# A change to a kernel

A Trainium2 kernel in raw Bass. Each change is traced through the code before it is run; then its result is given, and at the end why.

## The inputs

From the reference program:

~~~python
kernel_name = 'mk_cond_resid_d2_seqx_r4_ebd33e'
_drawn_inputs = setup_inputs
def setup_inputs(seed: int=0):
    np.random.seed(seed)
    _w = jnp.asarray
    def _rec_inputs():
        import jax
        import jax.numpy as jnp
        _rk = jax.random.key(seed)
        x = 7.22e-05 + 1 * jax.random.normal(jax.random.fold_in(_rk, 1), (8, 512, 256), jnp.float32)
        _lenS = 512 - jax.random.randint(jax.random.fold_in(_rk, 7), (8,), 0, max(1, 512 // 4) + 1, jnp.int32)
        _lenS2 = 512 - jax.random.randint(jax.random.fold_in(_rk, 8), (8,), 0, max(1, 512 // 4) + 1, jnp.int32)
        cond_8 = jax.random.uniform(jax.random.fold_in(_rk, 11), (8, 8), jnp.float32, 0.0, 0.999837)
        return (x, cond_8)
    x, cond_8 = _rec_inputs()
    def _L0_cond_setup():
        import jax, jax.numpy as jnp
        import numpy as np
        key = jax.random.key(seed)
        k1, k2, k3, k4, k5 = jax.random.split(key, 5)
        B, N, T, O, G = (32, 64, 256, 256, 8)
        x = jax.random.normal(k1, (B, N, T), dtype=jnp.float32)
        y = jax.random.uniform(k2, (B, G), dtype=jnp.float32)
        weight = jax.random.normal(k3, (G, O, T), dtype=jnp.float32) * (1.0 / np.sqrt(T))
        mask = jax.random.uniform(k4, (O, T), dtype=jnp.float32)
        bias = jax.random.normal(k5, (O,), dtype=jnp.float32)
        return {'x': x, 'y': y, 'weight': weight, 'mask': mask, 'bias': bias}
    _L0_cond_all = _L0_cond_setup()
    _L0_cond_in = {k: v for k, v in _L0_cond_all.items() if k in ('weight', 'mask', 'bias')}
    del _L0_cond_all
    def _L1_cond_setup():
        import jax, jax.numpy as jnp
        import numpy as np
        R = 16
        ALPHA = 32.0
        SCALING = ALPHA / R
        key = jax.random.key(seed)
        ks = jax.random.split(key, 6)
        B, T, C, O, E = (16, 375, 256, 256, 8)
        x = jax.random.normal(ks[0], (B, T, C), dtype=jnp.float32)
        w = jax.random.uniform(ks[1], (B, E), dtype=jnp.float32)
        W_base = jax.random.normal(ks[2], (O, C), dtype=jnp.float32) * 0.02
        b_base = jax.random.normal(ks[3], (O,), dtype=jnp.float32) * 0.02
        As = jax.random.normal(ks[4], (E, R, C), dtype=jnp.float32) * 0.02
        Bs = jax.random.normal(ks[5], (E, O, R), dtype=jnp.float32) * 0.02
        return {'x': x, 'w': w, 'W_base': W_base, 'b_base': b_base, 'As': As, 'Bs': Bs}
    _L1_cond_all = _L1_cond_setup()
    _L1_cond_in = {k: v for k, v in _L1_cond_all.items() if k in ('W_base', 'b_base', 'As', 'Bs')}
    del _L1_cond_all
    return {'x': x, 'cond_8': cond_8, 'L0_cond_weight': _L0_cond_in['weight'], 'L0_cond_mask': _L0_cond_in['mask'], 'L0_cond_bias': _L0_cond_in['bias'], 'L1_cond_W_base': _L1_cond_in['W_base'], 'L1_cond_b_base': _L1_cond_in['b_base'], 'L1_cond_As': _L1_cond_in['As'], 'L1_cond_Bs': _L1_cond_in['Bs']}
def setup_inputs(seed=0):
    import zlib
    import numpy as np
    out = dict(_drawn_inputs(seed))
    spreads = {}
    factors = {'L1_cond_b_base': 5.545}
    for name, (base, spread) in spreads.items():
        noise = np.random.default_rng([zlib.crc32(name.encode()), seed]).standard_normal(out[name].shape)
        drawn = base * np.exp(spread * noise) if base else spread * noise
        out[name] = jnp.asarray(drawn.astype(out[name].dtype))
    for name, factor in factors.items():
        out[name] = (out[name] * factor).astype(out[name].dtype)
    return out
~~~

## The kernel

This version passes the check below. Lines that stand in the diff are not repeated here, as marked.

~~~python
# ... lines 1 to 10 stand in the diff
    NB, _, XW = xT.shape
# ... lines 12 to 27 stand in the diff
        def pb(name, shape):
# ... lines 29 to 48 stand in the diff
        B_hi = sb("B_hi", [P, C], f32r)
# ... lines 50 to 118 stand in the diff
                if b >= 2:
                    pool.wait_ge(merge_mm, b - 1)
                pool.tensor_tensor(W0_lo[:, b % 2], W0[:, b], W0_hi[:, b % 2].bitcast(f32),
                                   ALU.subtract).then_inc(w0lo_done, 1)
            def m_lo(b):
                pool.wait_ge(mhi_done, b + 1)
                if b >= 2:
# ... lines 126 to 155 stand in the diff
            def m_hi(b):
                act.wait_ge(m_done, b + 1)
# ... lines 158 to 286 stand in the diff
                    pe.wait_ge(blo_done, 1)
                if b >= 2:
                    pe.wait_ge(w1_done, b - 1)
                for j in range(NT):
                    cols = slice(j * P, (j + 1) * P)
# ... lines 292 to 362 stand in the diff
    import concourse.bacc as bacc
    from concourse.bass_utils import run_bass_kernel_spmd
    P = 128
    x, cond, weight, mask, bias0, base, bias1, As, Bs = (
        np.asarray(a) for a in (x, cond_8, L0_cond_weight, L0_cond_mask, L0_cond_bias,
                                L1_cond_W_base, L1_cond_b_base, L1_cond_As, L1_cond_Bs))
    NB, TOK, C = x.shape
    G = weight.shape[0]
    NT = C // P
    TB = P // G
# ... lines 373 to 388 stand in the diff
    outT = nc.dram_tensor("outT_dram", (NB, NT, P, TOK), f32, kind="ExternalOutput").ap()
    conditional_residual_kernel(nc, *args, outT)
    r = run_bass_kernel_spmd(nc, [{f"{n}_dram": a for n, a in arrays.items()}], core_ids=[0])
    got = np.asarray(r.results[0]["outT_dram"])
    return np.ascontiguousarray(got.reshape(NB, C, TOK).transpose(0, 2, 1))
~~~

## The check

Each version is built for the chip and then run in the instruction-level simulator with its race detector on. The run must end, and the outputs must be finite and agree with the reference within bounds. A version can fail by a data race, a semaphore race, a deadlock, NaN or inf, wrong values, a read of memory that it has not written, or a refusal by the build. The simulator fills memory that was never written with NaN and refuses most reads of bytes that still belong to an earlier tile.

## Change 1, to the kernel above

~~~diff
--- before.py
+++ after.py
@@ -1,10 +1,11 @@
 import concourse.bass as bass
 from concourse import mybir
 from contextlib import ExitStack
-def conditional_residual_kernel(nc: bass.Bass, experts: bass.AP, small: bass.AP, mix: bass.AP,
-                                base: bass.AP, mask: bass.AP, xT: bass.AP, outT: bass.AP):
+def conditional_residual_kernel(nc: bass.Bass, packs: bass.AP, lora_in: bass.AP, base: bass.AP,
+                                first_lora: bass.AP, xT: bass.AP, outT: bass.AP):
     f32 = mybir.dt.float32
     f32r = mybir.dt.float32r
+    bf16 = mybir.dt.bfloat16
     ALU = mybir.AluOpType
     ACT = mybir.ActivationFunctionType
     P = 128
@@ -12,16 +13,22 @@
     NT = 2
     TOK = XW // NT
     C = base.shape[1] // NT
+    H = P
     NG = 8
     TB = P // NG
-    NK = C // TB
-    KPD = 4
-    NL = NK // KPD
-    SLOTS = NL * NT
+    KQ = 2
+    TQ = KQ * TB
+    NQ = C // TQ
+    MIXW = P
+    EXPW = KQ * C
+    PACKW = EXPW + NT * TQ
     SCALING = 32.0 / 16
-    OW, OB0, OB1, OAT, OA, OBT = 0, NB, NB + NT, NB + 2 * NT, NB + 2 * NT + C, NB + 2 * NT + 2 * C
-    SMALL = small.shape[1]
-    assert SMALL == OBT + C
+    LEAD = 4
+    XBUF = 4
+    W1BUF = 4
+    WARM = 10
+    assert packs.shape[1] == MIXW + NQ * PACKW
+    OB0, OB1, OA, OBT = NB, NB + NT, NB + 2 * NT, NB + 2 * NT + C
     with ExitStack() as ctx:
         def sb(name, shape, dt=f32):
             return ctx.enter_context(nc.sbuf_tensor(name, shape, dt))
@@ -29,20 +36,23 @@
             return ctx.enter_context(nc.psum_tensor(name, shape, f32))
         def sem(name):
             return ctx.enter_context(nc.semaphore(name))
-        small_sb = sb("small_sb", [P, SMALL])
-        cond_er = small_sb[:, OW:OW + NB]
-        bias0 = small_sb[:, OB0:OB0 + NT]
-        bias1 = small_sb[:, OB1:OB1 + NT]
-        A_t = small_sb[:, OAT:OAT + C].rearrange("p (j e) -> p j e", j=NT)
-        A_er = small_sb[:, OA:OA + C]
-        B_er = small_sb[:, OBT:OBT + C]
-        mix_sb = sb("mix_sb", [P, P])
+        packs_sb = sb("packs_sb", [P, MIXW + NQ * PACKW])
+        mix = packs_sb[:, 0:MIXW]
+        def pack(q):
+            at = MIXW + q * PACKW
+            return (packs_sb[:, at:at + EXPW].rearrange("p (k c) -> p k c", k=KQ),
+                    packs_sb[:, at + EXPW:at + PACKW].rearrange("p (j t) -> p j t", j=NT))
+        lora_sb = sb("lora_sb", [P, OBT + C])
+        cond_er = lora_sb[:, 0:NB]
+        bias0 = lora_sb[:, OB0:OB0 + NT]
+        bias1 = lora_sb[:, OB1:OB1 + NT]
+        A_er = lora_sb[:, OA:OA + C]
+        B_er = lora_sb[:, OBT:OBT + C]
         base_sb = sb("base_sb", [P, NT, C])
-        mask_sb = sb("mask_sb", [P, NT, C])
-        experts_sb = sb("experts_sb", [P, NK, C])
+        A_t = sb("A_t", [P, NT, P])
         x_sb = sb("x_sb", [P, NB, NT, TOK])
+        warm = sb("warm", [P, 512], bf16)
         ident = sb("ident", [P, P])
-        gate2 = sb("gate2", [P, NB])
         bias0_rep = sb("bias0_rep", [P, NT, NB])
         low_bias = sb("low_bias", [P, NB])
         bias_sb = sb("bias_sb", [P, NT, NB])
@@ -50,69 +60,86 @@
         B_lo = sb("B_lo", [P, C], f32r)
         A_hi = sb("A_hi", [P, 2, C], f32r)
         A_lo = sb("A_lo", [P, 2, C], f32r)
-        W1 = sb("W1", [P, NB, NT, C])
-        W1_hi = sb("W1_hi", [P, NB, NT, C], f32r)
-        W1_lo = sb("W1_lo", [P, NB, NT, C], f32r)
+        W1 = sb("W1", [P, W1BUF, NT, C])
+        W1_hi = sb("W1_hi", [P, W1BUF, NT, C], f32r)
+        W1_lo = sb("W1_lo", [P, W1BUF, NT, C], f32r)
         W0 = sb("W0", [P, NB, NT, C])
         W0_hi = sb("W0_hi", [P, 2, NT, C], f32r)
         W0_lo = sb("W0_lo", [P, 2, NT, C], f32r)
         M = sb("M", [P, 2, NT, C])
         M_hi = sb("M_hi", [P, 2, NT, C], f32r)
         M_lo = sb("M_lo", [P, 2, NT, C], f32r)
-        x_hi = sb("x_hi", [P, 2, NT, TOK], f32r)
-        x_lo = sb("x_lo", [P, 2, NT, TOK], f32r)
+        x_hi = sb("x_hi", [P, XBUF, NT, TOK], f32r)
+        x_lo = sb("x_lo", [P, XBUF, NT, TOK], f32r)
         out_sb = sb("out_sb", [P, 2, NT, TOK])
-        ps_out = [[pb(f"ps_out{i}{j}", [P, TOK]) for j in range(NT)] for i in range(2)]
+        ps_out = [pb(f"ps_out{i}", [P, TOK]) for i in range(2 * NT)]
         ps_merge = [pb(f"ps_merge{i}", [P, NT, C]) for i in range(2)]
         ps_lora = [pb(f"ps_lora{i}", [P, NT, C]) for i in range(2)]
-        ps_mix = ps_out[0]
-        ps_bias = ps_out[1][0]
-        small_in, mix_in, base_in, mask_in = sem("small_in"), sem("mix_in"), sem("base_in"), sem("mask_in")
-        experts_in = [sem(f"experts_in{i}") for i in range(NL)]
+        ps_mix = ps_out
+        ps_last = ps_lora[0][:, 0, :]
+        ps_low = ps_out[3][:, 0:1]
+        ps_bias = ps_out[3][:, 64:64 + NT * NB].rearrange("p (j b) -> p j b", j=NT)
+        mix_in, lora_arrived, base_in, first_lora_in = sem("mix_in"), sem("lora_arrived"), sem("base_in"), sem("first_lora_in")
+        pack_in = [sem(f"pack_in{q}") for q in range(NQ)]
         x_in = [sem(f"x_in{b}") for b in range(NB)]
-        ident_zero, ident_done = sem("ident_zero"), sem("ident_done")
-        gate_done, base_done, rep_done = sem("gate_done"), sem("base_done"), sem("rep_done")
-        u_done, low_done, bias_mm, bias_done = sem("u_done"), sem("low_done"), sem("bias_mm"), sem("bias_done")
-        bhi_done, blo_done = sem("bhi_done"), sem("blo_done")
+        warm_set, ident_zero, ident_done = sem("warm_set"), sem("ident_zero"), sem("ident_done")
+        base_done, rep_done, low_mm, low_done = sem("base_done"), sem("rep_done"), sem("low_mm"), sem("low_done")
+        bias_mm, bias_done, bhi_done, blo_done = sem("bias_mm"), sem("bias_done"), sem("bhi_done"), sem("blo_done")
         ahi_done, alo_done = sem("ahi_done"), sem("alo_done")
         lora_mm, w1_done, w1hi_done, w1lo_done = sem("lora_mm"), sem("w1_done"), sem("w1hi_done"), sem("w1lo_done")
         mix_mm, w0_done, w0hi_done, w0lo_done = sem("mix_mm"), sem("w0_done"), sem("w0hi_done"), sem("w0lo_done")
+        w0hi_first, w0lo_first, w0lo_second = sem("w0hi_first"), sem("w0lo_first"), sem("w0lo_second")
+        mlo_first = sem("mlo_first")
         merge_mm, m_done, mhi_done, mlo_done = sem("merge_mm"), sem("m_done"), sem("mhi_done"), sem("mlo_done")
         xhi_done, xlo_done = sem("xhi_done"), sem("xlo_done")
         apply_mm = sem("apply_mm")
-        out0_done, out1_done = sem("out0_done"), sem("out1_done")
+        out_done = [sem(f"out_done{j}") for j in range(NT)]
+        last_done = sem("last_done")
         stored = [[sem(f"stored{i}{j}") for j in range(NT)] for i in range(2)]
         block = ctx.enter_context(nc.Block())
         @block.sync
         def _(sp):
-            sp.dma_start(small_sb[:, :], small).then_inc(small_in, 16)
+            def load_pack(q):
+                at = MIXW + q * PACKW
+                sp.dma_start(packs_sb[:, at:at + PACKW], packs[:, at:at + PACKW]).then_inc(pack_in[q], 16)
+            head = MIXW + C
+            sp.dma_start(packs_sb[:, 0:head], packs[:, 0:head]).then_inc(mix_in, 16)
+            sp.dma_start(packs_sb[:, head:MIXW + PACKW], packs[:, head:MIXW + PACKW]).then_inc(pack_in[0], 16)
+            sp.dma_start(lora_sb[:, :], lora_in).then_inc(lora_arrived, 16)
+            load_pack(1)
+            load_pack(2)
             sp.dma_start(base_sb[:, :, :], base.rearrange("p (j o) -> p j o", j=NT)).then_inc(base_in, 16)
-            sp.dma_start(mix_sb[:, :], mix).then_inc(mix_in, 16)
-            for i in range(NL):
-                sp.dma_start(experts_sb[:, i * KPD:(i + 1) * KPD, :],
-                             experts[:, i * KPD:(i + 1) * KPD, :]).then_inc(experts_in[i], 16)
-                if i == 0:
-                    sp.dma_start(mask_sb[:, :, :], mask.rearrange("p (j o) -> p j o", j=NT)).then_inc(mask_in, 16)
+            for q in range(3, NQ):
+                load_pack(q)
             for b in range(NB):
                 sp.dma_start(x_sb[:, b], xT[b].rearrange("p (j n) -> p j n", j=NT)).then_inc(x_in[b], 16)
+                if b == 0:
+                    sp.dma_start(A_t[:, :, :], first_lora.rearrange("p (j e) -> p j e", j=NT)).then_inc(first_lora_in, 16)
             for b in range(NB):
-                for j, ready in enumerate((out0_done, out1_done)):
-                    sp.wait_ge(ready, b + 1)
-                    sp.dma_start(outT[b, j], out_sb[:, b % 2, j, :]).then_inc(stored[b % 2][j], 16)
+                for j in range(NT):
+                    if b < NB - 1 or j < NT - 1:
+                        sp.wait_ge(out_done[j], b + 1)
+                        sp.dma_start(outT[b, j], out_sb[:, b % 2, j, :]).then_inc(stored[b % 2][j], 16)
+            sp.wait_ge(last_done, 1)
+            sp.dma_start(outT[NB - 1, 1, :, 0:TOK // 2],
+                         out_sb[:, 1, 1, 0:TOK // 2]).then_inc(stored[1][1], 16)
+            sp.wait_ge(out_done[1], NB)
+            sp.dma_start(outT[NB - 1, 1, :, TOK // 2:TOK],
+                         out_sb[:, 1, 1, TOK // 2:TOK]).then_inc(stored[1][1], 16)
             for i in range(2):
                 for j in range(NT):
-                    sp.wait_ge(stored[i][j], 16 * (NB // 2))
+                    sp.wait_ge(stored[i][j], 16 * (NB // 2 + (i == 1 and j == 1)))
         @block.gpsimd
         def _(pool):
             pool.memset(ident[:, :], 0.0).then_inc(ident_zero, 1)
             pool.wait_ge(ident_zero, 1)
             pool.affine_select(out=ident[:, :], in_=ident[:, :], compare_op=ALU.not_equal, fill=1.0,
                                base=0, pattern=[[-1, P]], channel_multiplier=1).then_inc(ident_done, 1)
-            pool.wait_ge(bhi_done, 1)
-            pool.tensor_tensor(B_lo[:, :], B_er, B_hi[:, :].bitcast(f32), ALU.subtract).then_inc(blo_done, 1)
             def w1_lo(b):
                 pool.wait_ge(w1hi_done, b + 1)
-                pool.tensor_tensor(W1_lo[:, b], W1[:, b], W1_hi[:, b].bitcast(f32),
+                if b >= W1BUF:
+                    pool.wait_ge(merge_mm, b - W1BUF + 1)
+                pool.tensor_tensor(W1_lo[:, b % W1BUF], W1[:, b % W1BUF], W1_hi[:, b % W1BUF].bitcast(f32),
                                    ALU.subtract).then_inc(w1lo_done, 1)
             def w0_lo(b):
                 pool.wait_ge(w0hi_done, b + 1)
@@ -126,30 +153,34 @@
                     pool.wait_ge(apply_mm, 2 * (b - 1))
                 pool.tensor_tensor(M_lo[:, b % 2], M[:, b % 2], M_hi[:, b % 2].bitcast(f32),
                                    ALU.subtract).then_inc(mlo_done, 1)
+            w1_lo(0)
+            pool.wait_ge(w0hi_first, 1)
+            pool.tensor_tensor(W0_lo[:, 0, :, 0:H], W0[:, 0, :, 0:H], W0_hi[:, 0, :, 0:H].bitcast(f32),
+                               ALU.subtract).then_inc(w0lo_first, 1)
+            w1_lo(1)
+            w0_lo(1)
+            w1_lo(2)
+            w1_lo(3)
             for b in range(NB):
-                w1_lo(b)
-            w0_lo(0)
-            w0_lo(1)
-            for b in range(NB):
-                m_lo(b)
-                if b + 2 < NB:
+                if 2 <= b + 2 < NB:
                     w0_lo(b + 2)
+                if 4 <= b + 3 < NB:
+                    w1_lo(b + 3)
+                if b + 1 < NB:
+                    m_lo(b + 1)
         @block.scalar
         def _(act):
-            act.wait_ge(small_in, 16)
-            nc.scalar.activation(B_hi[:, :], B_er, ACT.Copy).then_inc(bhi_done, 1)
-            act.wait_ge(gate_done, 1)
             def a_hi(b):
                 if b >= 2:
                     act.wait_ge(lora_mm, b - 1)
                 nc.scalar.activation(A_hi[:, b % 2], A_er, ACT.Copy,
-                                     scale=gate2[:, b:b + 1]).then_inc(ahi_done, 1)
+                                     scale=cond_er[:, b:b + 1]).then_inc(ahi_done, 1)
             def w1_hi(b):
                 act.wait_ge(w1_done, b + 1)
-                nc.scalar.activation(W1_hi[:, b], W1[:, b], ACT.Copy).then_inc(w1hi_done, 1)
+                if b >= W1BUF:
+                    act.wait_ge(merge_mm, b - W1BUF + 1)
+                nc.scalar.activation(W1_hi[:, b % W1BUF], W1[:, b % W1BUF], ACT.Copy).then_inc(w1hi_done, 1)
             def w0_hi(b):
-                if b == 0:
-                    act.wait_ge(w0_done, SLOTS)
                 if b >= 2:
                     act.wait_ge(merge_mm, b - 1)
                 nc.scalar.activation(W0_hi[:, b % 2], W0[:, b], ACT.Copy).then_inc(w0hi_done, 1)
@@ -158,129 +189,169 @@
                 if b >= 2:
                     act.wait_ge(apply_mm, 2 * (b - 1))
                 nc.scalar.activation(M_hi[:, b % 2], M[:, b % 2], ACT.Copy).then_inc(mhi_done, 1)
-            def x_hi_(b):
+            def split_x_hi(b):
                 act.wait_ge(x_in[b], 16)
-                if b >= 2:
-                    act.wait_ge(apply_mm, 2 * (b - 1))
-                nc.scalar.activation(x_hi[:, b % 2], x_sb[:, b], ACT.Copy).then_inc(xhi_done, 1)
+                if b >= XBUF:
+                    act.wait_ge(apply_mm, 2 * (b - XBUF + 1))
+                nc.scalar.activation(x_hi[:, b % XBUF], x_sb[:, b], ACT.Copy).then_inc(xhi_done, 1)
             def out0(b):
                 act.wait_ge(apply_mm, 2 * b + 1)
                 if b == 0:
                     act.wait_ge(bias_done, 1)
                 if b >= 2:
                     act.wait_ge(stored[b % 2][0], 16 * (b // 2))
-                nc.scalar.activation(out_sb[:, b % 2, 0, :], ps_out[b % 2][0][:, :], ACT.Identity,
-                                     bias=bias_sb[:, 0, b:b + 1]).then_inc(out0_done, 1)
+                nc.scalar.activation(out_sb[:, b % 2, 0, :], ps_out[b % 2 * NT][:, :], ACT.Identity,
+                                     bias=bias_sb[:, 0, b:b + 1]).then_inc(out_done[0], 1)
+            act.wait_ge(lora_arrived, 16)
             a_hi(0)
+            nc.scalar.activation(B_hi[:, :], B_er, ACT.Copy, scale=SCALING).then_inc(bhi_done, 1)
             a_hi(1)
+            w1_hi(0)
+            a_hi(2)
+            act.wait_ge(w0_done, NQ // 2)
+            nc.scalar.activation(W0_hi[:, 0, :, 0:H], W0[:, 0, :, 0:H], ACT.Copy).then_inc(w0hi_first, 1)
+            w1_hi(1)
+            a_hi(3)
+            w1_hi(2)
+            split_x_hi(0)
+            act.wait_ge(w0_done, NQ)
+            nc.scalar.activation(W0_hi[:, 0, :, H:C], W0[:, 0, :, H:C], ACT.Copy).then_inc(w0hi_done, 1)
+            w0_hi(1)
+            w1_hi(3)
+            m_hi(0)
+            split_x_hi(1)
+            w0_hi(2)
+            split_x_hi(2)
             for b in range(NB):
-                w1_hi(b)
-                if b + 2 < NB:
-                    a_hi(b + 2)
-            w0_hi(0)
-            w0_hi(1)
-            x_hi_(0)
-            x_hi_(1)
-            for b in range(NB):
-                m_hi(b)
-                if b + 2 < NB:
-                    w0_hi(b + 2)
-                if b >= 1:
-                    out0(b - 1)
-                    if b + 1 < NB:
-                        x_hi_(b + 1)
-            out0(NB - 1)
+                if 4 <= b + 3 < NB:
+                    w1_hi(b + 3)
+                if b + 4 < NB:
+                    a_hi(b + 4)
+                if b + 1 < NB:
+                    m_hi(b + 1)
+                if b + 3 < NB:
+                    split_x_hi(b + 3)
+                out0(b)
+                if b + 3 < NB:
+                    w0_hi(b + 3)
+            b = NB - 1
+            act.wait_ge(apply_mm, 2 * b + 2)
+            act.wait_ge(stored[b % 2][1], 16 * (b // 2))
+            nc.scalar.activation(out_sb[:, b % 2, 1, 0:TOK // 2], ps_out[b % 2 * NT + 1][:, 0:TOK // 2], ACT.Identity,
+                                 bias=bias_sb[:, 1, b:b + 1]).then_inc(last_done, 1)
         @block.vector
         def _(dve):
-            dve.wait_ge(small_in, 16)
-            nc.vector.tensor_scalar(gate2[:, :], cond_er, SCALING, None, ALU.mult).then_inc(gate_done, 1)
-            for j in range(NT):
-                last = nc.vector.tensor_copy(bias0_rep[:, j, :], bias0[:, j:j + 1].to_broadcast([P, NB]))
-            last.then_inc(rep_done, 1)
-            dve.wait_ge(gate_done, 1)
+            nc.vector.memset(warm[:, :], 0.0).then_inc(warm_set, 1)
             def a_lo(b):
                 dve.wait_ge(ahi_done, b + 1)
                 if b >= 2:
                     dve.wait_ge(lora_mm, b - 1)
-                nc.vector.scalar_tensor_tensor(out=A_lo[:, b % 2], in0=A_er, scalar=gate2[:, b:b + 1],
+                nc.vector.scalar_tensor_tensor(out=A_lo[:, b % 2], in0=A_er, scalar=cond_er[:, b:b + 1],
                                                in1=A_hi[:, b % 2].bitcast(f32),
                                                op0=ALU.mult, op1=ALU.subtract).then_inc(alo_done, 1)
             def w1(b):
                 dve.wait_ge(lora_mm, b + 1)
-                nc.vector.tensor_tensor(W1[:, b], ps_lora[b % 2][:, :, :], base_sb[:, :, :],
+                if b >= W1BUF:
+                    dve.wait_ge(m_done, b - W1BUF + 1)
+                    dve.wait_ge(w1lo_done, b - W1BUF + 1)
+                nc.vector.tensor_tensor(W1[:, b % W1BUF], ps_lora[b % 2][:, :, :], base_sb[:, :, :],
                                         ALU.add).then_inc(w1_done, 1)
-            def w0(s):
-                j, i = s % NT, s // NT
-                dve.wait_ge(mix_mm, s + 1)
-                if s == 0:
-                    dve.wait_ge(mask_in, 16)
-                m = mask_sb[:, j, i * KPD * TB:(i + 1) * KPD * TB].rearrange("p (k t) -> p k t", t=TB)
+            def w0(q):
+                dve.wait_ge(mix_mm, q + 1)
+                dve.wait_ge(pack_in[q], 16)
+                ts = slice(q * TQ, (q + 1) * TQ)
                 nc.vector.tensor_tensor(
-                    W0[:, :, j, i * KPD * TB:(i + 1) * KPD * TB].rearrange("p b (k t) -> p k b t", t=TB),
-                    ps_mix[s % 2][:, :].rearrange("p (k b t) -> p k b t", k=KPD, t=TB),
-                    m.unsqueeze(2).to_broadcast([P, KPD, NB, TB]),
+                    W0[:, :, :, ts].rearrange("p b j t -> p j b t"),
+                    ps_mix[q % 4][:, :].rearrange("p (j b t) -> p j b t", j=NT, t=TQ),
+                    pack(q)[1].unsqueeze(2).to_broadcast([P, NT, NB, TQ]),
                     ALU.mult).then_inc(w0_done, 1)
-            def x_lo_(b):
+            def split_x_lo(b):
                 dve.wait_ge(xhi_done, b + 1)
-                if b >= 2:
-                    dve.wait_ge(apply_mm, 2 * (b - 1))
-                nc.vector.tensor_tensor(x_lo[:, b % 2], x_sb[:, b], x_hi[:, b % 2].bitcast(f32),
+                if b >= XBUF:
+                    dve.wait_ge(apply_mm, 2 * (b - XBUF + 1))
+                nc.vector.tensor_tensor(x_lo[:, b % XBUF], x_sb[:, b], x_hi[:, b % XBUF].bitcast(f32),
                                         ALU.subtract).then_inc(xlo_done, 1)
             def m(b):
                 dve.wait_ge(merge_mm, b + 1)
-                if b >= 2:
-                    dve.wait_ge(mlo_done, b - 1)
-                nc.vector.tensor_tensor(M[:, b % 2], ps_merge[b % 2][:, :, :], W1[:, b],
+                if b == 2:
+                    dve.wait_ge(mlo_first, 1)
+                if b >= 3:
+                    dve.wait_ge(mlo_done, b - 2)
+                nc.vector.tensor_tensor(M[:, b % 2], ps_merge[b % 2][:, :, :], W1[:, b % W1BUF],
                                         ALU.add).then_inc(m_done, 1)
             def out1(b):
                 dve.wait_ge(apply_mm, 2 * b + 2)
                 if b >= 2:
                     dve.wait_ge(stored[b % 2][1], 16 * (b // 2))
-                nc.vector.tensor_scalar(out_sb[:, b % 2, 1, :], ps_out[b % 2][1][:, :],
-                                        bias_sb[:, 1, b:b + 1], None, ALU.add).then_inc(out1_done, 1)
+                nc.vector.tensor_scalar(out_sb[:, b % 2, 1, :], ps_out[b % 2 * NT + 1][:, :],
+                                        bias_sb[:, 1, b:b + 1], None, ALU.add).then_inc(out_done[1], 1)
+            w0(0)
             a_lo(0)
+            dve.wait_ge(bhi_done, 1)
+            nc.vector.scalar_tensor_tensor(out=B_lo[:, :], in0=B_er, scalar=SCALING, in1=B_hi[:, :].bitcast(f32),
+                                           op0=ALU.mult, op1=ALU.subtract).then_inc(blo_done, 1)
+            a_lo(1)
+            w0(1)
             dve.wait_ge(base_in, 16)
             dve.wait_ge(ident_done, 1)
             for j in range(NT):
                 diag = base_sb[:, j, j * P:(j + 1) * P]
                 last = nc.vector.tensor_tensor(diag, diag, ident[:, :], ALU.add)
             last.then_inc(base_done, 1)
-            a_lo(1)
             dve.wait_ge(base_done, 1)
-            dve.wait_ge(u_done, 1)
-            nc.vector.tensor_scalar(low_bias[:, :], gate2[:, :], ps_bias[:, 0:1], None, ALU.mult).then_inc(low_done, 1)
+            w1(0)
+            w0(2)
+            w0(3)
+            a_lo(2)
+            w1(1)
+            w0(4)
+            w0(5)
+            a_lo(3)
+            w1(2)
+            w0(6)
+            w0(7)
+            dve.wait_ge(w0hi_done, 1)
+            nc.vector.tensor_tensor(W0_lo[:, 0, :, H:C], W0[:, 0, :, H:C], W0_hi[:, 0, :, H:C].bitcast(f32),
+                                    ALU.subtract).then_inc(w0lo_second, 1)
+            w1(3)
+            for j in range(NT):
+                last = nc.vector.tensor_copy(bias0_rep[:, j, :], bias0[:, j:j + 1].to_broadcast([P, NB]))
+            last.then_inc(rep_done, 1)
+            dve.wait_ge(low_mm, 1)
+            nc.vector.tensor_scalar(low_bias[:, :], cond_er, ps_low, SCALING, ALU.mult, ALU.mult).then_inc(low_done, 1)
+            split_x_lo(0)
+            m(0)
+            dve.wait_ge(mhi_done, 1)
+            nc.vector.tensor_tensor(M_lo[:, 0], M[:, 0], M_hi[:, 0].bitcast(f32), ALU.subtract).then_inc(mlo_first, 1)
+            dve.wait_ge(bias_mm, 1)
+            for j in range(NT):
+                last = nc.vector.tensor_scalar(bias_sb[:, j, :], ps_bias[:, j, :], bias1[:, j:j + 1], None, ALU.add)
+            last.then_inc(bias_done, 1)
+            dve.wait_ge(bias_done, 1)
             for b in range(NB):
-                w1(b)
-                if b + 2 < NB:
-                    a_lo(b + 2)
-                if b == 1:
-                    dve.wait_ge(bias_mm, 1)
-                    for j in range(NT):
-                        last = nc.vector.tensor_scalar(bias_sb[:, j, :], ps_bias[:, 64 + j * NB:64 + (j + 1) * NB],
-                                                       bias1[:, j:j + 1], None, ALU.add)
-                    last.then_inc(bias_done, 1)
-                if b == 3:
-                    w0(0)
-                    w0(1)
-                if b >= 4:
-                    for s in range(2 * (b - 3), min(2 * (b - 2), SLOTS)):
-                        w0(s)
-            x_lo_(0)
-            x_lo_(1)
-            for b in range(NB):
-                m(b)
+                if 4 <= b + 3 < NB:
+                    w1(b + 3)
                 if b >= 1:
                     out1(b - 1)
-                    if b + 1 < NB:
-                        x_lo_(b + 1)
-            dve.wait_ge(bias_done, 1)
-            out1(NB - 1)
+                if b + 1 < NB:
+                    m(b + 1)
+                if b + 4 < NB:
+                    a_lo(b + 4)
+                if b == 0:
+                    split_x_lo(1)
+                if b + 2 < NB:
+                    split_x_lo(b + 2)
+            b = NB - 1
+            dve.wait_ge(apply_mm, 2 * b + 3)
+            dve.wait_ge(stored[b % 2][1], 16 * (b // 2))
+            nc.vector.tensor_scalar(out_sb[:, b % 2, 1, TOK // 2:TOK], ps_last,
+                                    bias_sb[:, 1, b:b + 1], None, ALU.add).then_inc(out_done[1], 1)
         @block.tensor
         def _(pe):
             def three(out, hi_l, lo_l, hi_r, lo_r, first, last):
-                nc.tensor.matmul(out, lo_l, hi_r, start=first, stop=False)
-                nc.tensor.matmul(out, hi_l, lo_r, start=False, stop=False)
-                return nc.tensor.matmul(out, hi_l, hi_r, start=False, stop=last)
+                nc.tensor.matmul(out, hi_l, hi_r, start=first, stop=False)
+                nc.tensor.matmul(out, lo_l, hi_r, start=False, stop=False)
+                return nc.tensor.matmul(out, hi_l, lo_r, start=False, stop=last)
             def lora(b):
                 pe.wait_ge(alo_done, b + 1)
                 if b == 0:
@@ -292,71 +363,95 @@
                     mm = three(ps_lora[b % 2][:, j, :], A_hi[:, b % 2, cols], A_lo[:, b % 2, cols],
                                B_hi[:, :], B_lo[:, :], True, True)
                 mm.then_inc(lora_mm, 1)
-            def mixed(s):
-                j, i = s % NT, s // NT
-                pe.wait_ge(experts_in[i], 16)
-                if s == 0:
+            def mixed(q):
+                if q == 0:
                     pe.wait_ge(mix_in, 16)
-                if s >= 2:
-                    pe.wait_ge(w0_done, s - 1)
-                for k in range(KPD):
-                    mm = nc.tensor.matmul(ps_mix[s % 2][:, k * P:(k + 1) * P],
-                                          experts_sb[:, i * KPD + k, j * P:(j + 1) * P], mix_sb[:, :],
-                                          start=True, stop=True)
+                else:
+                    pe.wait_ge(pack_in[q], 16)
+                if q >= 4:
+                    pe.wait_ge(w0_done, q - 3)
+                dst = ps_mix[q % 4][:, :].rearrange("p (j b k t) -> p j b k t", j=NT, k=KQ, t=TB)
+                for k in range(KQ):
+                    if q == 0 and k == 1:
+                        pe.wait_ge(pack_in[0], 16)
+                    for j in range(NT):
+                        mm = nc.tensor.matmul(dst[:, j, :, k, :], pack(q)[0][:, k, j * P:(j + 1) * P], mix,
+                                              start=True, stop=True)
                 mm.then_inc(mix_mm, 1)
+            def merge_half(b, i):
+                rows = slice(i * P, (i + 1) * P)
+                for j in range(NT):
+                    mm = three(ps_merge[b % 2][:, i, :], W0_hi[:, b % 2, j, rows], W0_lo[:, b % 2, j, rows],
+                               W1_hi[:, b % W1BUF, j], W1_lo[:, b % W1BUF, j], j == 0, j == NT - 1)
+                return mm
             def merge(b):
-                pe.wait_ge(w0lo_done, b + 1)
+                pe.wait_ge(w0lo_done, b)
                 pe.wait_ge(w1lo_done, b + 1)
                 if b >= 2:
                     pe.wait_ge(m_done, b - 1)
+                merge_half(b, 0)
+                merge_half(b, 1).then_inc(merge_mm, 1)
+            def apply(b):
+                if b == 0:
+                    pe.wait_ge(mlo_first, 1)
+                else:
+                    pe.wait_ge(mlo_done, b)
+                pe.wait_ge(xlo_done, b + 1)
                 for i in range(NT):
-                    for j in range(NT):
-                        rows = slice(i * P, (i + 1) * P)
-                        mm = three(ps_merge[b % 2][:, i, :], W0_hi[:, b % 2, j, rows], W0_lo[:, b % 2, j, rows],
-                                   W1_hi[:, b, j], W1_lo[:, b, j], j == 0, j == NT - 1)
-                mm.then_inc(merge_mm, 1)
-            def apply(b):
-                pe.wait_ge(mlo_done, b + 1)
-                pe.wait_ge(xlo_done, b + 1)
-                for i, done in enumerate((out0_done, out1_done)):
                     if b >= 2:
-                        pe.wait_ge(done, b - 1)
+                        pe.wait_ge(out_done[i], b - 1)
                     cols = slice(i * P, (i + 1) * P)
-                    for j in range(NT):
-                        mm = three(ps_out[b % 2][i][:, :], M_hi[:, b % 2, j, cols], M_lo[:, b % 2, j, cols],
-                                   x_hi[:, b % 2, j], x_lo[:, b % 2, j], j == 0, j == NT - 1)
-                    mm.then_inc(apply_mm, 1)
-            pe.wait_ge(small_in, 16)
+                    whole = b < NB - 1 or i < NT - 1
+                    for n in [slice(0, TOK)] if whole else [slice(0, TOK // 2), slice(TOK // 2, TOK)]:
+                        for j in range(NT):
+                            bank = ps_out[b % 2 * NT + i][:, n] if n.start == 0 else ps_last
+                            mm = three(bank, M_hi[:, b % 2, j, cols], M_lo[:, b % 2, j, cols],
+                                       x_hi[:, b % XBUF, j, n], x_lo[:, b % XBUF, j, n], j == 0, j == NT - 1)
+                        mm.then_inc(apply_mm, 1)
+            pe.wait_ge(warm_set, 1)
+            for _ in range(WARM):
+                nc.tensor.matmul(ps_merge[0][:, :, :], warm[:, 0:P], warm[:, :], start=True, stop=True)
+            mixed(0)
+            lora(0)
+            mixed(1)
+            lora(1)
+            mixed(2)
+            mixed(3)
+            mixed(4)
+            lora(2)
+            mixed(5)
+            mixed(6)
+            mixed(7)
+            pe.wait_ge(w0lo_first, 1)
+            pe.wait_ge(w1lo_done, 1)
+            merge_half(0, 0)
+            lora(3)
+            pe.wait_ge(w0lo_second, 1)
+            merge_half(0, 1).then_inc(merge_mm, 1)
+            pe.wait_ge(first_lora_in, 16)
+            pe.wait_ge(w0_done, NQ)
             for j in range(NT):
-                mm = nc.tensor.matmul(ps_bias[:, 0:1], A_t[:, j, :], bias0[:, j:j + 1], start=(j == 0), stop=(j == NT - 1))
-            mm.then_inc(u_done, 1)
-            lora(0)
-            lora(1)
+                mm = nc.tensor.matmul(ps_low, A_t[:, j, :], bias0[:, j:j + 1], start=(j == 0), stop=(j == NT - 1))
+            mm.then_inc(low_mm, 1)
+            merge(1)
             pe.wait_ge(low_done, 1)
             pe.wait_ge(rep_done, 1)
             pe.wait_ge(base_done, 1)
             for i in range(NT):
                 cols = slice(i * P, (i + 1) * P)
-                dst = ps_bias[:, 64 + i * NB:64 + (i + 1) * NB]
                 for j in range(NT):
-                    nc.tensor.matmul(dst, base_sb[:, j, cols], bias0_rep[:, j, :], start=(j == 0), stop=False)
-                mm = nc.tensor.matmul(dst, B_er[:, cols], low_bias[:, :], start=False, stop=True)
+                    nc.tensor.matmul(ps_bias[:, i, :], base_sb[:, j, cols], bias0_rep[:, j, :], start=(j == 0), stop=False)
+                mm = nc.tensor.matmul(ps_bias[:, i, :], B_er[:, cols], low_bias[:, :], start=False, stop=True)
             mm.then_inc(bias_mm, 1)
-            lora(2)
-            lora(3)
-            mixed(0)
-            mixed(1)
-            for b in range(4, NB):
-                lora(b)
-                for s in range(2 * (b - 3), min(2 * (b - 2), SLOTS)):
-                    mixed(s)
-            merge(0)
-            pe.wait_ge(w0_done, SLOTS)
+            apply(0)
+            lora(4)
             pe.wait_ge(bias_done, 1)
-            for b in range(NB):
+            for b in range(1, NB):
                 if b + 1 < NB:
                     merge(b + 1)
                 apply(b)
+                if b + LEAD < NB:
+                    lora(b + LEAD)
 def kernel(x, cond_8, L0_cond_weight, L0_cond_mask, L0_cond_bias,
            L1_cond_W_base, L1_cond_b_base, L1_cond_As, L1_cond_Bs):
     import numpy as np
@@ -373,16 +468,21 @@
     R = As.shape[1]
     def halves(a):
         return np.ascontiguousarray(a.reshape(NT, P, -1).transpose(1, 0, 2).reshape(P, -1))
-    experts = np.ascontiguousarray(weight.reshape(G, C, C // TB, TB).transpose(0, 3, 2, 1).reshape(P, C // TB, C))
+    KQ = 2
+    TQ = KQ * TB
+    NQ = C // TQ
     mix = np.zeros((G, TB, NB, TB), cond.dtype)
     for t in range(TB):
         mix[:, t, :, t] = cond.T
+    experts = weight.reshape(G, C, NQ, KQ, TB).transpose(0, 4, 2, 3, 1).reshape(P, NQ, KQ * C)
+    masks = mask.reshape(NT, P, NQ, TQ).transpose(1, 2, 0, 3).reshape(P, NQ, NT * TQ)
+    packs = np.concatenate([mix.reshape(P, P), np.concatenate([experts, masks], axis=2).reshape(P, -1)], axis=1)
     A_er = As.reshape(G * R, C)
-    small = np.concatenate([np.repeat(cond.T, R, axis=0), halves(bias0[:, None]), halves(bias1[:, None]),
-                            halves(A_er.T), A_er, Bs.transpose(0, 2, 1).reshape(G * R, C)], axis=1)
+    lora = np.concatenate([np.repeat(cond.T, R, axis=0), halves(bias0[:, None]), halves(bias1[:, None]),
+                           A_er, Bs.transpose(0, 2, 1).reshape(G * R, C)], axis=1)
     xT = np.ascontiguousarray(x.transpose(0, 2, 1).reshape(NB, NT, P, TOK).transpose(0, 2, 1, 3).reshape(NB, P, NT * TOK))
-    arrays = {"experts": experts, "small": np.ascontiguousarray(small), "mix": mix.reshape(P, P),
-              "base": halves(base.T), "mask": halves(mask), "xT": xT}
+    arrays = {"packs": packs, "lora": lora, "base": halves(base.T), "first_lora": halves(A_er.T), "xT": xT}
+    arrays = {n: np.ascontiguousarray(a) for n, a in arrays.items()}
     nc = bacc.Bacc("TRN2", target_bir_lowering=False, num_devices=1)
     f32 = mybir.dt.float32
     args = [nc.dram_tensor(f"{n}_dram", a.shape, f32, kind="ExternalInput").ap() for n, a in arrays.items()]
~~~

### Trace

**1. The hunks, in order.**
- Signature and constants: NB=8, NT=2, TB=16, KQ=2, TQ=32, NQ=8, EXPW=512, PACKW=576, MIXW=128, XBUF=W1BUF=4.
- Buffers: `packs_sb` and `lora_sb` replace the separate inputs. `W1*` go from 8 to 4 slots, `x_hi/x_lo` from 2 to 4. `warm` and `A_t` are new; `gate2` goes.
- PSUM: four `ps_out`, two `ps_merge`, two `ps_lora`. Aliases are `ps_mix` = `ps_out`, `ps_low` and `ps_bias` in `ps_out[3]`, `ps_last` in `ps_lora[0]`.
- Semaphores: `w0hi_first`, `w0lo_first`, `w0lo_second`, `mlo_first`, `low_mm`, `last_done`, `pack_in`, the `out_done` list.
- Sync: split first load, split last store. Pool, Scalar, Vector, Tensor: new schedules; B and the first M_lo move to Vector; the product order changes in `three`.
- Host: repacked arrays.

**2. Space.** Large SBUF parts in bytes per partition: packs 18944, x_sb 32768, x_hi+x_lo 32768, three W1 24576, W0 16384, W0 splits 8192, three M 12288, out 8192. With about 13 KB of small ones this is near 167 KB, well under 208 KiB. PSUM takes 4+2+2 = 8 banks, all there are.

**3. Do the packed layouts agree?** The host transpose `(0, 4, 2, 3, 1)` gives [g,t | q | k,c], so partition g*16+t matches `mix`. The matmul writes `dst[:, j, :, k, :]`, at j*256+b*32+k*16+t. `w0` reads `(j b t)` with t=32, the same address. The mask is [j][32] per q. Output and inputs are [128,2,8,32], three free dims each. Names in `arrays` follow the signature's order. The layout is consistent.

**4. First load.** `head = MIXW + C` covers mix and k=0 of pack 0. `mixed(0)` waits `mix_in`, then `pack_in[0]` before k=1. `w0(0)` waits `pack_in[0]` for the mask. Covered.

**5. Mix banks.** `mixed(4)` reuses `ps_out[0]` after `w0_done >= 1`; `mixed(7)` uses bank 3 after 4. Each start clears bits across the bank, but these products never accumulate, so earlier columns keep their data. `ps_low` is written after `w0_done >= 8`. Can Tensor write `ps_bias` while Vector reads `ps_low` in the same bank? `pe.wait_ge(low_done, 1)` stands before it. `apply(0)` uses banks 0 and 1 only; `apply(1)`, banks 2 and 3, follows `pe.wait_ge(bias_done, 1)`. No collision here.

**6. Scaling.** B_hi and B_lo split 2*B, and A is gated by cond alone: the product keeps the factor 2. The bias path uses unscaled `B_er` with `low_bias` = cond*u*2. `A_t` holds A_er.T in halves, shape [128,2,128]. Values agree. `tensor_scalar` takes one fp32 PSUM pointer and one immediate; that operand form is readable by Vector.

**7. First merge in halves.** Columns 0:128 of W0 come from q=0..3, and Scalar waits `w0_done` 4. Pool subtracts after `w0hi_first`; Tensor waits `w0lo_first` and `w1lo_done` 1. The second half: Scalar waits 8, Vector waits `w0hi_done` 1 and raises `w0lo_second`, Tensor waits it. `lora(3)` between the halves uses `ps_lora[1]`, another bank. The second half's start clears bits of a group already closed. The ten warm products write `ps_merge[0]` before this, on the same in-order engine, from a memset that `warm_set` covers.

**8. Shifted counts.** Is any count off by one? `w0lo_done` starts with b=1, so `merge(b)` waiting b is exact. `w0hi_done` is 1 for b=0's second half, so `w0_lo(1)` waiting 2 is exact. `mlo_done` starts at b=1: `apply(b)` waits b, and `m(b)` waits b-2 for b>=3, which is M_lo(b-2). For b=2 it waits `mlo_first`. Slot 0 of M_lo, written by Vector, is rewritten by `m_lo(2)` after `apply_mm` 2. Exact.

**9. W1 with four slots.** `w1(4)` overwrites slot 0: `m_done` 1 closes the read in m(0), `w1lo_done` 1 closes Pool's, and through its wait Scalar's. `w1_hi(4)` and `w1_lo(4)` wait `merge_mm` 1, so merge(0) has read slot 0. For b=7, slot 3, the counts are 4. Closed on each reader.

**10. x with four slots.** `split_x_hi(4)` waits `apply_mm` 2, the end of apply(0); b=7 waits 8, the end of apply(3). apply waits `xlo_done`, so Vector's read of the old x_hi is also past.

**11. Startup deadlock?** Tensor: mixed 0, lora 0, mixed 1, lora 1, mixed 2-4, lora 2, mixed 5-7, half, lora 3, half. Vector's a_lo(2) needs a_hi(2), behind w1_hi(0), which needs w1(0), earlier on Vector. a_lo(3) needs a_hi(3), behind W0_hi first (w0_done 4, met by w0(3)) and w1_hi(1) (met by w1(1)). w1(3) needs lora(3), behind `w0lo_first` and `w1lo_done` 1, both reachable. `mhi_done` 1 sits behind w0_hi(1) and w1_hi(3), and w1(3) is issued already. `bias_mm` needs merge(1): `w0lo_done` 1 and `w1lo_done` 2 from Pool's prefix. All proceed.

**12. Steady state.** lora(4) needs `alo_done` 5: Vector trip 0 passes m(1) with merge_mm 2, and Scalar a_hi(4) needs lora_mm 3. merge(2) needs w0lo 2, w1lo 3, m_done 1. apply(1) needs mlo_done 1 from Pool trip 0. lora(5) needs a_lo(5), after w1(4), out1(0), m(2); merge(2) precedes lora(5). A middle trip, b=3: merge(4) needs w1lo 5, w0lo 4 and m_done 3; apply(3) needs m_lo(3), behind w1_lo(5), whose w1(5) needs only lora(5). out0 and out1 wait on applies already issued. Tail trips drop terms only. No cycle.

**13. Last output.** `apply_mm` reaches 14 after b=6, then 15, 16, 17. Scalar waits 16 and reads `ps_out[3]` columns 0:256; Vector waits 17 and reads `ps_last`. Could `ps_last` overwrite what w1(6) reads? merge(6) waited `w1lo_done` 7, which follows w1(6), and Tensor is past it. The two `out_sb` halves are disjoint.

**14. `stored[1][1]`.** Trips 1, 3 and 5 give 48; two final stores give 80 = 16*(4+1). Vector's wait for 48 might be seen beside the first final increment. That store is issued only after `last_done`, which follows Scalar's own wait for 48, so the original three stores alone meet the threshold. The two final stores share the semaphore, and only the full 80 is awaited. `out_done[1]` reaches 8 from Vector alone.

**15. Operand forms.** The warm product writes [P,2,256] from a [P,512] operand, and mixed writes [P,8,16] from [P,128]. Counts are equal, each output is one bank, and dtypes pair. The Trainium skill does not say how the builder compares such shapes; this stays a small residual risk.

**16. Weighing.** No fault was found. The riskiest new access is the final product's half in `ps_lora[0]`, closed by merge(6)'s `pe.wait_ge(w1lo_done, b + 1)`. The forecast is that the version will pass.

Verdict before the run: it passes the check (chance of passing: 88 in 100).

### Result

The version passed the check.

## Why change 1 passed

A near version failed with a semaphore race:

~~~text
SemaphoreRace: Pool (I-124) increments semaphore 140:w0lo_done from 1 to 2 and is not ordered after PE (I-556)'s wait for it >= 1, which can be met by DVE (I-353) (incremented it to 1) and also by this update: on hardware the wait may pass after either.
~~~

From that version to this one (the hunks that bear on the fault; 6 others are left out):

~~~diff
--- before.py
+++ after.py
@@ -88,5 +89,6 @@
         lora_mm, w1_done, w1hi_done, w1lo_done = sem("lora_mm"), sem("w1_done"), sem("w1hi_done"), sem("w1lo_done")
         mix_mm, w0_done, w0hi_done, w0lo_done = sem("mix_mm"), sem("w0_done"), sem("w0hi_done"), sem("w0lo_done")
-        w0hi_first, w0lo_first = sem("w0hi_first"), sem("w0lo_first")
+        w0hi_first, w0lo_first, w0lo_second = sem("w0hi_first"), sem("w0lo_first"), sem("w0lo_second")
+        mlo_first = sem("mlo_first")
         merge_mm, m_done, mhi_done, mlo_done = sem("merge_mm"), sem("m_done"), sem("mhi_done"), sem("mlo_done")
         xhi_done, xlo_done = sem("xhi_done"), sem("xlo_done")
@@ -309,5 +313,5 @@
             dve.wait_ge(w0hi_done, 1)
             nc.vector.tensor_tensor(W0_lo[:, 0, :, H:C], W0[:, 0, :, H:C], W0_hi[:, 0, :, H:C].bitcast(f32),
-                                    ALU.subtract).then_inc(w0lo_done, 1)
+                                    ALU.subtract).then_inc(w0lo_second, 1)
             w1(3)
             for j in range(NT):
@@ -382,5 +386,5 @@
                 return mm
             def merge(b):
-                pe.wait_ge(w0lo_done, b + 1)
+                pe.wait_ge(w0lo_done, b)
                 pe.wait_ge(w1lo_done, b + 1)
                 if b >= 2:
@@ -419,5 +427,5 @@
             merge_half(0, 0)
             lora(3)
-            pe.wait_ge(w0lo_done, 1)
+            pe.wait_ge(w0lo_second, 1)
             merge_half(0, 1).then_inc(merge_mm, 1)
             pe.wait_ge(first_lora_in, 16)
~~~

The easiest place to break was the first merge, whose `W0_lo` slot 0 is filled by two engines. Pool writes columns `0:H` and Vector writes `H:C`, while Pool also goes on to `w0_lo(1)`.

In the near version Vector's subtraction and Pool's `w0_lo` both raised `w0lo_done`, and Tensor waited `pe.wait_ge(w0lo_done, 1)`. Vector needed `w0hi_done` 1 and Pool's `w0_lo(1)` needed 2, but nothing ordered Pool's increment after Vector's or after Tensor's wait. The message names a Pool increment (likely `w0_lo(1)`), PE's wait for 1 and the DVE increment. If Pool came first, `merge_half(0, 1)` could read `W0_lo` columns `H:C` unwritten (not run).

The rule comes from the message: a wait must not be satisfiable by an update that is ordered neither after it nor after the increments it counts. Here Vector's subtraction raises only `w0lo_second`, Tensor waits `pe.wait_ge(w0lo_second, 1)`, and `w0lo_done` belongs to Pool alone. `merge` therefore waits `w0lo_done` for b rather than b + 1. `mlo_first` gives `M_lo` the same split.

In this version `ps_last` puts the second half of the last output in `ps_lora[0]`, a different bank from the one Scalar reads, which avoids the bank-level collision that the Trainium skill's page "PSUM — Partial Sum Buffer" describes. No message shown reports such a collision.

On a chip. No chip run of this version is shown, and a pass in the simulator leaves that open.

The trace in hindsight. The forecast was right. Steps 7 and 8 decided it: `w0lo_first` for Pool's half, `w0lo_second` for Vector's, and `w0lo_done` starting at b=1. They tested the counts but never asked whether a second engine raises the same semaphore, which is the near version's fault.

Step 12 is false where it says "w1(5) needs only lora(5)": `w1(5)` also waits `m_done` 2 and `w1lo_done` 2. The first comes from `m(1)` in Vector's trip 0 and the second from Pool's prefix, so the absence of a cycle stands.

Step 13 closes the reuse of `ps_lora[0]` correctly through `w1lo_done` 7, but does not say that the separate bank avoids a collision with Scalar's read. The pass settles the operand-shape doubt of step 15 for the builder, and the checker's view of the shared `stored[1][1]` in step 14.

To carry over. When part of a buffer's work moves to another engine, list every instruction that increments each completion semaphore. Where two engines raise the same one and nothing orders the later increment after the wait or after the increments that the wait counts, give each its own semaphore and recount the waits.
